# A change to a kernel

A Trainium2 kernel in Tile. Each change is traced through the code before it is run; then its result is given, and at the end why.

## The inputs

The reference program's inputs, by name, type and shape:

~~~text
x: float32 [1, 64, 64, 96]
L0_conv_in_proj_w: float32 [96, 384]
L0_conv_conv_w: float32 [192, 1, 3, 3]
L0_conv_conv_b: float32 [192]
L0_conv_x_proj_w: float32 [192, 38]
L0_conv_dt_proj_w: float32 [6, 192]
L0_conv_dt_proj_b: float32 [192]
L0_conv_A_log: float32 [192, 16]
L0_conv_D_skip: float32 [192]
L0_conv_out_proj_w: float32 [192, 96]
L0_conv_ln_g: float32 [192]
L0_conv_ln_b: float32 [192]
L1_conv_in_proj_w: float32 [384, 96]
L1_conv_conv_w: float32 [192, 1, 3, 3]
L1_conv_conv_b: float32 [192]
L1_conv_x_proj_weight: float32 [4, 38, 192]
L1_conv_dt_projs_weight: float32 [4, 192, 6]
L1_conv_dt_projs_bias: float32 [4, 192]
L1_conv_A_logs: float32 [4, 192, 16]
L1_conv_Ds: float32 [4, 192]
L1_conv_ln_gamma: float32 [192]
L1_conv_ln_beta: float32 [192]
L1_conv_out_proj_w: float32 [96, 192]
~~~

## The kernel

This version passes the check below. Parts that the changes do not touch are left out, as marked.

~~~python
from contextlib import ExitStack
from functools import partial
import concourse.bass as bass
import concourse.tile as tile
from concourse import mybir
from concourse._compat import with_exitstack
from concourse.masks import make_identity
F32 = mybir.dt.float32
BF16 = mybir.dt.bfloat16
AF = mybir.ActivationFunctionType
ALU = mybir.AluOpType
AX = mybir.AxisListType
PSUM = bass.MemoryType.PSUM
DRAM = bass.MemoryType.DRAM
HW = 64
L = HW * HW
# ... lines 17 to 21 left out
TC = 1024
HT = TC // 2
NCH = L // TC
SR = HT // HW
# ... lines 26 to 33 left out
HALF = (slice(0, 64), slice(64, 128))
# ... lines 35 to 47 left out
):
# ... lines 49 to 113 left out
    ) as ldp:
# ... lines 115 to 118 left out
        for g in range(8):
# ... lines 120 to 122 left out
            nc.scalar.copy(
# ... lines 124 to 128 left out
    def columns(t, h, cols):
        return t.rearrange("p (c r w) -> p w c r", c=NCH, w=HW)[:, cols]
    def of_columns(t, h):
        return t.rearrange("p (w c h r) -> p w c h r", c=NCH, h=2, r=SR)[:, :, :, h, :]
    def along(d, t):
        return t[:, ::-1] if d else t
    def scan_weights(l, p, queue):
# ... lines 136 to 142 left out
        for d in range(D):
            r = slice(NB + RK * d, NB + RK * d + RK)
            rr = slice(RK * d, RK * d + RK)
            hi = slice(64 * d, 64 * d + 64)
            c0 = NB + 2 * RK + NS * d
            for half in HALF:
                for to, of in ((slice(0, NC - NS), slice(0, NC - NS)), (slice(NC - NS, NC), slice(c0, c0 + NS))):
                    queue.dma_start(
                        out=w[half, d, 0:2, to],
                        in_=xpw[lp, :, d, of].rearrange("(b p) c -> p b c", b=2),
                    )
                    queue.dma_start(out=w[half, d, 2, to], in_=xpw[lp, hi, 2, of])
# ... lines 155 to 158 left out
                for b, (of, q) in enumerate(((HALF[0], d), (HALF[1], d), (hi, 2))):
                    queue.dma_start(
                        out=v[NC : NC + 1, d, b, half],
                        in_=alb[lp, of, q, NS : NS + 1].rearrange("p o -> o p"),
# ... lines 163 to 210 left out
    def near_scans(weights, later):
        xw, dwb = (v[0] for v in weights[:2])
        WN = 4 * NEAR
        with ExitStack() as sc:
# ... lines 215 to 241 left out
            for T in range(3):
# ... lines 243 to 252 left out
                for h in range(2):
                    pe.matmul(
                        of_columns(ps[:, 1, 0:NEAR], h), wide[h],
                        columns(u[T], h, slice(0, k)), start=True, stop=True,
                    )
                    pe.matmul(
                        of_columns(ps[:, 1, NEAR : 2 * NEAR], 1 - h), wide[h],
                        columns(u[T], h, slice(HW - k, HW))[:, ::-1, ::-1, ::-1],
                        start=True, stop=True,
                    )
                for q, copy in enumerate((act.copy, dve.tensor_copy)):
                    copy(us[:, T, q], ps[:, q, 0 : 2 * NEAR])
# ... lines 265 to 272 left out
            act.copy(xq[:, 0], pj[:, 0])
# ... lines 274 to 319 left out
            def steps_of(T):
                for h, half in enumerate(HALF):
                    act.copy(dt[half, T, h], v[half, T])
# ... lines 323 to 329 left out
            def sums_of(T):
                for h, half in enumerate(HALF):
                    act.copy(S[half, T, h], sums[half, T])
# ... lines 333 to 335 left out
            def reach():
# ... lines 337 to 345 left out
                pe.transpose(Bf[0:1, at : at + 128], most[:, len(kinds), 0:1], ident)
            def reached():
                ps = Bf[0:1, at : at + 128]
# ... lines 349 to 352 left out
            B, cb, at = [], [], 0
            for n, m0, m1 in kinds:
                B.append([])
                t = once.tile([128, m1 - m0, 4 * n], F32, name=f"ncb{n}")
                for m in range(m0, m1):
                    dst = Bf[:, at : at + 4 * n]
                    if n == NEAR:
                        for s in (slice(0, 512), slice(512, WN)):
# ... lines 361 to 368 left out
                    at += 4 * n
# ... lines 370 to 372 left out
                B[-1] = Bf[:, at - 4 * n * (m1 - m0) : at]
# ... lines 374 to 377 left out
            def states(j):
                T, ks = units[j]
                o = 0
                for i in ks:
                    n, m0, m1 = kinds[i]
                    for m in range(m0, m1):
                        yield n, m, slice(o, o + 4 * n)
                        o += 4 * n
            def operands(j):
                T, ks = units[j]
                long = sum(4 * kinds[i][0] * (kinds[i][2] - kinds[i][1]) for i in ks)
# ... lines 389 to 397 left out
                for n, of in {n: None for n, m, s in states(j)}.items():
# ... lines 399 to 412 left out
            def scan(j):
# ... lines 414 to 431 left out
                for i in ks:
                    n, m0, m1 = kinds[i]
                    s = slice(o, o + 4 * n * (m1 - m0))
                    (dve if j == len(units) - 1 else pool).tensor_mul(hc[:, s], h[:, s], cb[i])
                    o = s.stop
            def add(j):
# ... lines 438 to 446 left out
                for n, m, s in states(j):
                    w = min(n, HW)
                    of = hc[:, s].rearrange("p (s k w) -> p k s w", s=4, w=w)
# ... lines 450 to 452 left out
                    for r0, r1 in zip(cuts, cuts[1:]):
                        pe.matmul(
                            blocks[:, r0:r1, :, 0:w], fold2, of[:, r0:r1],
# ... lines 456 to 460 left out
            def sum_up(T):
# ... lines 462 to 467 left out
                nears = [(to.rearrange("p (k w) -> p k w", w=HW), of) for to, of in nears]
                for h, half in enumerate(HALF):
                    for d, cols in enumerate((slice(0, k), slice(HW - k, HW))):
                        of = along(d, ps[half, 2 + d].rearrange("p k w -> p w k")).rearrange(
                            "p w k -> p k w"
                        )
                        of = along(d, of).rearrange("p k (c h r) -> p k c h r", c=NCH, h=2)
                        nears.append((columns(yT[half], h, cols), of[:, :, :, h, :]))
                for to, of in nears:
                    dve.tensor_add(to, of, to)
# ... lines 478 to 508 left out
    GROUPS = [
        (p, d, c if d == 0 else NCH - 1 - c)
        for p in range(2) for d in (1 - p, p) for c in range(NCH)
    ]
    def far_scans(weights):
        xw, dwb, (am, *_) = (v[0] for v in weights)
        with ExitStack() as sc:
# ... lines 516 to 523 left out
            halves = [slice(0, HT), slice(HT, TC)]
            load_exp_ln()
            def chunk(k, p, d, c):
                first = c == (NCH - 1 if d else 0)
                cols = TC // HW
                us = []
                for T in range(3):
                    ps = pps.tile([128, TC], F32, tag="m", name=f"fu{k}_{T}")
                    for h in range(2):
# ... lines 533 to 538 left out
                        for q, s in enumerate(halves):
                            w0 = cols * c + cols // 2 * q
                            nc.tensor.matmul(
                                of_columns(ps[:, s], h), wide[h],
                                columns(u[T], h, slice(w0, w0 + cols // 2)), start=True, stop=True,
                            )
                    t = pre.tile([128, TC], F32, tag=f"us{T}", name=f"fus{k}_{T}")
                    nc.scalar.copy(t, ps)
# ... lines 547 to 554 left out
                nc.scalar.copy(xd[0:NC], ps)
# ... lines 556 to 559 left out
                nc.scalar.copy(B3, xd[0:NB])
                for r, of in ((32, xd), (64, xd), (64, left)):
                    q = slice(r, r + 32)
                    nc.gpsimd.tensor_sub(left[q], of[q], B3[q])
                    nc.gpsimd.tensor_copy(B3[q], left[q])
                for T in range(3):
                    ps = pps.tile([128, TC], F32, tag="m", name=f"fpd{k}_{T}")
# ... lines 567 to 571 left out
                    w, ln, t, dt, du, S = (
                        pre.tile([128, TC], F32, tag=nm, name=f"f{nm}{k}_{T}")
# ... lines 574 to 589 left out
                    nc.scalar.copy(sums[:, T : T + 1], along(d, S)[:, TC - 1 : TC])
                    yp = pps.tile([128, TC], F32, tag="y", name=f"fy{k}_{T}")
                    for m in range(NP):
                        cb, a, b, wt, h = (
                            mn.tile([128, TC], F32, tag=nm, name=f"f{nm}{k}_{T}_{m}")
# ... lines 595 to 597 left out
                        B = pps.tile([128, TC], F32, tag="B", name=f"fB{k}_{T}_{m}")
# ... lines 599 to 610 left out
                        nc.scalar.copy(carry[:, T, m : m + 1], along(d, h)[:, TC - 1 : TC])
# ... lines 612 to 616 left out
                    for h, half in enumerate(HALF):
                        if p == 0:
                            to, of = y[T][half, HT * c : HT * (c + 1)], yp[half, halves[h]]
                        else:
                            to = columns(y[T][half], h, slice(cols * c, cols * (c + 1)))
                            of = of_columns(yp[half], h)
                        nc.vector.tensor_add(to, of, to)
            for k, (p, d, c) in enumerate(GROUPS):
                chunk(k, p, d, c)
    def scans(weights, pps, ready, later):
        xw, dwb, _ = weights
# ... lines 628 to 636 left out
        with ExitStack() as sc:
# ... lines 638 to 643 left out
            halves = [slice(0, HT), slice(HT, TC)]
            state = [{} for _ in GROUPS]
# ... lines 646 to 648 left out
            room = [(nm, [128, HT], F32, 1) for nm in ("w", "ln")]
            room += [("turn", [128, HT // 2], F32, 1)]
            room += [(f"{nm}{T}", [128, HT], F32, 1) for nm in ("sp", "su") for T in range(3)]
            room += [("BT", [128, 8, NS], F32, 2)]
            room += [(f"duT{e}", [128, 2, 3, 64], F32, 1) for e in range(4)]
            room += [("B3", [NB, TC], BF16, 3)]
            for tag, shape, kind, bufs in room:
                pre.tile(shape, kind, tag=tag, name=f"{tag}room", bufs=bufs)
# ... lines 657 to 660 left out
            def views(t, c):
                k = SR // 2
# ... lines 663 to 668 left out
            def prelude(k):
# ... lines 670 to 672 left out
                def turn(T):
                    t = pre.tile([128, HT // 2], F32, tag="turn", name=f"turn{k}_{T}")
                    v = views(u[T], c)[1][0]
                    t3 = t.rearrange("p (r w) -> p r w", w=HW)
                    act.copy(t3, v)
                    act.copy(v[:, :, ::-1], t3)
                def project(h):
                    ps = me["pj", h] = spare(f"pj{k}_{h}", tags[h])
# ... lines 681 to 685 left out
                def projected(h):
                    act.copy(xd[0:NC, halves[h]], me["pj", h][0:NC])
                def first_part(h):
                    if h == 0:
                        me["B3"] = pre.tile([NB, TC], BF16, tag="B3", name=f"B3{k}", bufs=3)
                    act.copy(me["B3"][:, halves[h]], me["pj", h][0:NB])
# ... lines 692 to 696 left out
                def next_part(part, h):
                    q = slice(0, 64 - 32 * part)
                    act.copy(me["B3"][q, halves[h]], me["pj", h][q])
# ... lines 700 to 709 left out
                def tokens_B_out():
                    t = me["BT"] = pre.tile([128, 8, NS], F32, tag="BT", name=f"BT{k}", bufs=2)
                    act.copy(
# ... lines 713 to 716 left out
                def tokens_du(e):
                    ps = me["ps"] = me["tu", e] = spare(
                        f"tu{k}_{e}", "v" if k else ("y2", "v", "b0", "b1")[e]
# ... lines 720 to 725 left out
                def tokens_du_out(e):
                    t = me["duT", e] = pre.tile(
                        [128, 2, 3, 64], F32, tag=f"duT{e}", name=f"duT{k}_{e}"
                    )
                    copy = act.copy if k or e < 2 else dve.tensor_copy
                    copy(t, me["tu", e][:, 0:384].rearrange("p (b h c) -> p h b c", h=2, c=64))
                def delta(T):
                    def begin():
                        ps = me["pd", T] = spare(f"pd{k}_{T}", tags[2 + T])
# ... lines 735 to 739 left out
                    def new(nm, own):
                        t = me[nm, T] = pre.tile(
                            [128, HT], F32, tag=f"{nm}{T}" if own else nm, name=f"{nm}{k}_{T}"
# ... lines 743 to 760 left out
                    def whole():
# ... lines 762 to 786 left out
                    return [
                        begin, absolute, positive, exponent, logarithm, plus, missed,
                        found, whole, times,
                    ]
                def spread(T):
                    for nm, of in (("dt", "sp"), ("du", "su")):
                        t = me[nm, T] = pre.tile(
                            [128, TC], F32, tag=f"{nm}{T}", name=f"{nm}{k}_{T}"
                        )
                        queue = sp if k or nm == "dt" else pool
                        both(t.rearrange("p (h t) -> p h t", h=2), me[of, T], queue)
# ... lines 798 to 806 left out
                at = {
# ... lines 808 to 810 left out
                for h in range(2):
                    o = at[h]
# ... lines 813 to 821 left out
                steps += zip(at[2:], (rows, tokens_B, tokens_B_out))
# ... lines 823 to 880 left out
            def products(k):
# ... lines 882 to 886 left out
                for i, (slot, counts) in enumerate(turns):
# ... lines 888 to 890 left out
                    for s, count in enumerate(counts):
                        steps += [
                            (slot + s + 0.1, lambda i=i, at=at: product(k, i, *at))
                            for at in todo[:count]
# ... lines 895 to 897 left out
            def product(k, i, e, h, n, engine=act):
                me = state[k]
                if (h, n) == (0, 0):
                    me["bT", i, e] = mn.tile(
                        [128, 2, 3, 2, 64], F32, tag="bT", name=f"bT{k}_{i}{e}", bufs=7
# ... lines 903 to 908 left out
            def in_psum(c, ready):
                r = ready["r", c] = pps.tile([128, HT], F32, tag="y0", name=f"r{c}")
                act.copy(r, chunk(u[0], c))
            def early_norms():
                steps = []
                squares = [chunk(u[T], 0) for T in range(3)]
                for c, lead, at, end in ((3, 0, 3, 9), (2, 4, 9, 15), (1, 12, 15, 21)):
                    me, mean = {}, chunk(u[1], c)
                    def average(me, c, of, T, what):
                        if T == 0:
                            me[what] = spare(f"{what}{c}")
                        pe.matmul(me[what], pos, of[T], start=(T == 0), stop=(T == 2))
                    def keep(me, mean):
                        act.copy(mean, me["em"])
# ... lines 923 to 929 left out
                    of = [chunk(y[T], c) for T in range(3)]
                    for T in range(3):
                        steps += [
                            (lead + T, partial(average, me, c, of, T, "em")),
                            (at + 2 * T, partial(centre, T, c, mean)),
                            (at + 2 * T + 1, partial(square, T, c)),
                            (end + T, partial(average, me, c, squares, T, "ev")),
                        ]
                    steps += [(lead + 2.5, partial(keep, me, mean)), (end + 2.5, partial(root, me, c))]
                me, of = {}, [chunk(y[T], 0) for T in range(3)]
                for T, at in enumerate((24, 26, 28)):
                    steps += [(at, partial(average, me, 0, of, T, "em"))]
                steps += [(28, lambda: ready.update(mean=me["em"]))]
                steps += [(23.2, partial(in_psum, 3, ready))]
                return [(PER * (len(GROUPS) - 1) + at, step) for at, step in steps]
# ... lines 945 to 951 left out
            def fetch_c(k, m):
                cb = state[k]["C", m] = mn.tile([128, TC], F32, tag="cb", name=f"cb{k}_{m}")
# ... lines 954 to 986 left out
            def stage_s(j):
# ... lines 988 to 990 left out
                first = 0 if d == 0 else NCH - 1
# ... lines 992 to 995 left out
            def stage_k(j):
                k, T, m = units[j]
                p, d, c = GROUPS[k]
                if c != (NCH - 1 if d == 0 else 0):
                    act.copy(carry[:, T, m : m + 1], along(d, live["h", j])[:, TC - 1 : TC])
# ... lines 1001 to 1012 left out
                        pe.matmul(f(ps), ident, view, start=(q == 0), stop=False)
                ps = live["y", T]
                for h, half in enumerate(HALF):
                    pe.matmul(
                        ps[half], fold[:, 0:64], v[:, halves[h]], start=False, stop=(m == NP - 1)
                    )
            def stage_y(j):
                k, T, m = units[j]
                p, d, c = GROUPS[k]
                if m == NP - 1:
                    ps = live.pop(("y", T))
                    parts = [(chunk(y[T], c), lambda s: s)] if (p, d) != (1, 1) else views(y[T], c)
                    for view, f in parts:
                        act.copy(view, f(ps))
            steps = [
                (PER * (k - 1) + slot, n, step)
                for k in range(len(GROUPS)) for n, (slot, step) in enumerate(prelude(k))
            ]
            steps += [(at, len(steps) + n, step) for n, (at, step) in enumerate(early_norms())]
            steps.sort(key=lambda at: at[:2])
            def unit(step, at):
                if 0 <= at < N:
                    step(at)
            for j in range(N + LAG + 2):
                for ahead, odd in ((4, 0), (1, 1)):
                    k, i = divmod(j + ahead, PER)
                    if i % 6 == 0 and 0 <= k < len(GROUPS):
                        fetch_c(k, i // 3 + odd)
                unit(stage_B if j % 2 else stage_t, j + 1)
                while early and early[0][0] < j + 1:
                    early.pop(0)[1]()
                unit(stage_a, j + 2)
                if j % 2 == 0:
                    unit(stage_b, j)
                unit(stage_r, j - LAG)
                unit(stage_s, j)
                unit(stage_k, j - 1)
                unit(stage_y, j - LAG - 1)
                unit(stage_c, j - 1)
                while steps and steps[0][0] < j + 1:
                    steps.pop(0)[2]()
    def start_y(mul, ds, T, s=slice(0, L // 2)):
        mul(y[T][:, s], u[T][:, s], ds[:, T : T + 1])
    def head(l, xT, w):
        ipw_s, v, ds = w["ipw"], w["v"], w["ds"]
        with ExitStack() as sc:
            cv = sc.enter_context(tc.tile_pool(name=f"cv{l}", bufs=1, reuse_waits="tile"))
            cw = sc.enter_context(tc.tile_pool(name=f"cw{l}", bufs=4, reuse_waits="tile"))
            cvp = sc.enter_context(tc.tile_pool(name=f"cvp{l}", bufs=1, space=PSUM, reuse_waits="tile"))
            pad = [cv.tile([128, NCH, SR + 2, HW + 2], F32, name=f"pad{l}_{b}") for b in range(3)]
            for t in pad:
                pool.memset(t[:, :, :, 0:1], 0.0)
                pool.memset(t[:, :, :, HW + 1 : HW + 2], 0.0)
                pool.memset(t[HALF[0], 0, 0, 1 : HW + 1], 0.0)
                pool.memset(t[HALF[1], NCH - 1, SR + 1, 1 : HW + 1], 0.0)
            diag = cv.tile([128, 9, 128], F32, name=f"diag{l}")
            for k in range(9):
                act.mul(diag[:, k, :], ident, v[:, 2, V_CW + k : V_CW + k + 1])
            gst = cv.tile([DM, 7], F32, name=f"gst{l}")
            gm, rs = gst[:, 2:3], gst[:, 5:6]
            dve.bn_aggr(gst[:, 0:2], w["st"].rearrange("p a b -> p (a b)"))
            W2 = HW + 2
            def room(name, tag):
                return cvp.tile([128, HT], F32, tag=f"p{tag}", name=name)
            small = room(f"pm{l}", 0)
            pe.matmul(small[0:DM, 0:1], gav, gst[:, 0:1], start=True, stop=True)
            dve.tensor_copy(gm, small[0:DM, 0:1])
            dve.tensor_sub(gst[:, 3:4], gst[:, 0:1], gm)
            dve.tensor_mul(gst[:, 3:4], gst[:, 3:4], gst[:, 3:4])
            dve.tensor_add(gst[:, 4:5], gst[:, 3:4], gst[:, 1:2])
            pe.matmul(small[0:DM, 1:2], gav, gst[:, 4:5], start=True, stop=True)
            act.activation(rs, small[0:DM, 1:2], AF.Ln, bias=eps5[0:DM])
            act.activation(rs, rs, AF.Exp, scale=-0.5)
            ws = cv.tile([DM + 1, 2 * DI], F32, name=f"ws{l}")
            low = cv.tile([DM, DM + 1], F32, name=f"low{l}")
            pool.memset(low, 0.0)
            dve.scalar_tensor_tensor(low[:, DM:], gm, -1.0, rs, ALU.mult, ALU.mult)
            offset = room(f"of{l}", 1)[0 : DM + 1, 0 : 2 * DI]
            pe.matmul(offset, low, ipw_s, start=True, stop=True)
            dve.tensor_scalar_mul(ws[0:DM], ipw_s, rs)
# ... lines 1093 to 1099 stand in the diff
                        ps[half], ws[:, 64 * b : 64 * b + 64], xT[:, g * 512 : (g + 1) * 512],
# ... lines 1101 to 1107 stand in the diff
                )
            def borders(b):
                t, n = pad[b], NCH - 1
                row = slice(1, HW + 1)
                h0, h1 = HALF
                sp.dma_start(out=t[h1, :, 0, row], in_=t[h0, :, SR, row])
                sp.dma_start(out=t[h0, 1:, 0, row], in_=t[h1, :n, SR, row])
# ... lines 1115 to 1121 stand in the diff
                        ps[half], ws[:, DI + 64 * b : DI + 64 * b + 64],
                        xT[:, g * 512 : (g + 1) * 512], start=True, stop=True,
                    )
            def gated(b, c):
                sz = cw.tile([128, HT], F32, tag="sz", name=f"sz{l}_{b}_{c}", bufs=8)
                act.activation(sz, live.pop(("z", b, c)), AF.Silu)
                sp.dma_start(out=szd[l][b, :, HT * c : HT * (c + 1)], in_=sz)
            taps = [(i, j) for i in (1, 0, 2) for j in range(3)]
            def weight(b, i, j):
                k = V_CW + 3 * i + j
                return v[:, b, k : k + 1]
            def source(b, s, i, j):
                return pad[b][:, s, i : i + SR, j : j + HW]
            def silu(b, cut, of):
                act.activation(
                    u[b][:, cut].rearrange("p (c r w) -> p c r w", r=SR, w=HW), of(), AF.Silu,
                    bias=v[:, b, V_CB : V_CB + 1],
                )
            def whole(of):
# ... lines 1141 to 1147 stand in the diff
                    source(b, c, i, j), start=(k == 0), stop=(k == 8),
# ... lines 1149 to 1162 stand in the diff
                else:
                    dve.scalar_tensor_tensor(acc, of, wk, acc, ALU.mult, ALU.add)
            def tap_act(b, c, k):
                t = cw.tile(
                    [128, HT], F32, tag="tap" if k else "sum", name=f"tap{l}_{b}_{c}_{k}",
                    bufs=3 if k else 2,
                )
                live["tap" if k else "sum", b, c, k] = t
                act.mul(t.rearrange("p (r w) -> p r w", w=HW), source(b, c, *taps[k]), weight(b, *taps[k]))
            def tap_pool(b, c, k):
                acc = live["sum", b, c, 0]
                pool.tensor_add(acc, acc, live.pop(("tap", b, c, k)))
# ... lines 1175 to 1230 stand in the diff
        with ExitStack() as sc:
            fin = sc.enter_context(tc.tile_pool(name=f"fin{l}", bufs=3, reuse_waits="tile"))
            fps = sc.enter_context(tc.tile_pool(name=f"fps{l}", bufs=2, space=PSUM, reuse_waits="tile"))
            order = range(NCH - 1, -1, -1)
            sz = {}
            for c in order:
                for T in range(3):
                    t = sz[c, T] = fin.tile(
                        [128, HT], F32, tag=f"sz{T}", name=f"szt{l}_{c}_{T}", bufs=4
                    )
                    nc.sync.dma_start(out=t, in_=szd[l][T, :, HT * c : HT * (c + 1)])
                cut = slice(TC * c, TC * (c + 1))
                nc.sync.dma_start(out=xT[:, cut], in_=xs[:, cut])
            live = {}
            def centre(c):
                cut = slice(HT * c, HT * (c + 1))
                pm = fps.tile([128, HT], F32, tag="m", name=f"m_{l}_{c}")
                for T in range(3):
                    nc.tensor.matmul(pm, pos, y[T][:, cut], start=(T == 0), stop=(T == 2))
                for T in range(3):
                    nc.vector.tensor_sub(y[T][:, cut], y[T][:, cut], pm)
                    sq = live[c, T] = fin.tile([128, HT], F32, tag=f"sq{T}", name=f"sq{l}_{c}_{T}")
                    nc.scalar.activation(sq, y[T][:, cut], AF.Square)
            def scale(c):
                cut = slice(HT * c, HT * (c + 1))
                pv = fps.tile([128, HT], F32, tag="v", name=f"v_{l}_{c}", bufs=1)
                for T in range(3):
                    nc.tensor.matmul(pv, pos, live[c, T], start=(T == 0), stop=(T == 2))
                rstd = live[c] = fin.tile([128, HT], F32, tag="rstd", name=f"rstd{l}_{c}")
                if c == order[0]:
                    load_exp_ln()
                nc.scalar.activation(rstd, pv, AF.Ln, bias=eps5)
                nc.scalar.activation(rstd, rstd, AF.Exp, scale=-0.5)
            def gated(c):
                cut = slice(HT * c, HT * (c + 1))
                rstd = live.pop(c)
                for T in range(3):
                    q = live[c, T] = fin.tile([128, HT], F32, tag=f"g{T}", name=f"g{l}_{c}_{T}")
                    gain, bias = v[:, T, V_G : V_G + 1], v[:, T, V_B : V_B + 1]
                    nc.vector.scalar_tensor_tensor(
                        q, y[T][:, cut], gain, rstd, ALU.mult, ALU.mult
                    )
                    nc.vector.scalar_tensor_tensor(q, q, bias, sz[c, T], ALU.add, ALU.mult)
            def project(c):
                gs = [live.pop((c, T)) for T in range(3)]
                po = fps.tile([DM, 2, HT], F32, tag="o", name=f"o{l}_{c}")
                for T in range(3):
                    for h, half in enumerate(HALF):
                        nc.tensor.matmul(
                            po[:, h], op[half, T, :], gs[T][half], start=(T == 0), stop=(T == 2)
                        )
                for h in range(2):
                    g = 2 * c + h
                    cut = slice(g * 512, (g + 1) * 512)
                    nc.vector.tensor_add(xT[:, cut], po[:, h], xT[:, cut])
                    nc.vector.bn_stats(w["next"][:, g, :], xT[:, cut])
                    nc.sync.dma_start(out=xs[:, cut], in_=xT[:, cut])
            steps = (centre, lambda c: (scale(c), gated(c)), project)
            for i in range(NCH + len(steps) - 1):
                for lag, step in enumerate(steps):
                    if 0 <= i - lag < NCH:
                        step(order[i - lag])
    def last_tail(w, xT, pps, ready):
        op, v = w["op"], w["v"]
        with ExitStack() as sc:
            fin = sc.enter_context(tc.tile_pool(name="fin1", bufs=1, reuse_waits="tile"))
            order = range(NCH - 1, -1, -1)
            blocks = range(3)
            sz, live = {}, dict(ready)
            def cut(c):
                return slice(HT * c, HT * (c + 1))
            for c in order:
                for T in blocks:
                    sz[c, T] = fin.tile([128, HT], F32, tag=f"sz{c}{T}", name=f"szt{c}_{T}")
            for c in order:
                for T in blocks:
                    sp.dma_start(out=sz[c, T], in_=szd[1][T, :, cut(c)])
                xc = slice(TC * c, TC * (c + 1))
                sp.dma_start(out=xT[:, xc], in_=xs[:, xc])
            def gain(T):
# ... lines 1311 to 1322 left out
            def root(c):
                r = live["r", c] = pps.tile([128, HT], F32, tag="y0", name=f"r{c}")
                if c:
                    act.copy(r, u[0][:, cut(c)])
# ... lines 1327 to 1331 left out
            def result(c, T):
                q = live["g", c, T] = fin.tile(
                    [128, HT], F32, tag=f"g{T}", name=f"g{c}_{T}", bufs=3
# ... lines 1335 to 1347 left out
            def gated(c, T):
# ... lines 1349 to 1374 left out
            def tokens(c):
                for h in range(2):
# ... lines 1377 to 1379 left out
                    for j in range(4):
                        t = slice(g * HT + 128 * j, g * HT + 128 * (j + 1))
                        pe.transpose(pt[:, j], xT[:, t], ident[0:DM, 0:DM])
                    ob = fin.tile([128, 4, DM], F32, tag="ob", name=f"ob{g}", bufs=4)
                    (dve.tensor_copy if g == 1 else act.copy)(ob, pt)
# ... lines 1385 to 1390 left out
            for T in (0, 1):
                gated(3, T)
            scaled(3, 2)
            root(2)
            gated(3, 2)
            scaled(2, 0)
            gated(2, 0)
# ... lines 1398 to 1408 left out
            gated(2, 1)
# ... lines 1410 to 1417 left out
            gated(1, 0)
# ... lines 1419 to 1425 left out
            for T in (0, 1):
                gated(0, T)
# ... lines 1428 to 1465 left out
def _packed(inputs):
# ... lines 1467 to 1492 left out
    lo, hi = slice(0, 128), slice(128, DI)
    for l in range(2):
        for p in range(2):
            for d in range(2):
                xw, dw, al, bi = direction(l, 2 * p + d)
                for T, rows, ch in ((d, lo, lo), (2, slice(64 * d, 64 * d + 64), hi)):
# ... lines 1499 to 1531 left out
~~~

## The check

Each version is built for the chip and then run in the instruction-level simulator with its race detector on. The run must end, and the outputs must be finite and agree with the reference within bounds. A version can fail by a data race, a semaphore race, a deadlock, NaN or inf, wrong values, a read of memory that it has not written, or a refusal by the build. The simulator fills memory that was never written with NaN and refuses most reads of bytes that still belong to an earlier tile. Tile gives a tile its slot at its first write; tiles of one tag take their slots in the order in which the code first writes them, while other ready work may be reordered; a deadlock over slots is found when the kernel is built.

## Change 1, to the kernel above

~~~diff
--- before.py
+++ after.py
@@ -1093,7 +1093,7 @@
             dve.tensor_copy(ws[DM:], offset[DM:])
             live = {}
             def project(b, c):
-                ps = live["in", b, c] = room(f"in{l}_{b}_{c}", c % 2)
+                ps = live["in", b, c] = room(f"in{l}_{b}_{c}", (c + c // 2) % 2)
                 for h, half in enumerate(HALF):
                     g = 2 * c + h
                     pe.matmul(
@@ -1101,7 +1101,7 @@
                         start=True, stop=True,
                     )
             def padded(b, c):
-                copy = dve.tensor_copy if (b, c) in ((0, 2), (0, 1)) else act.copy
+                copy = dve.tensor_copy if (b, c) == (1, 2) else act.copy
                 copy(
                     pad[b][:, c, 1 : SR + 1, 1 : HW + 1],
                     live.pop(("in", b, c)).rearrange("p (r w) -> p r w", w=HW),
@@ -1115,7 +1115,7 @@
                 sp.dma_start(out=t[h0, :, SR + 1, row], in_=t[h1, :, 1, row])
                 sp.dma_start(out=t[h1, :n, SR + 1, row], in_=t[h0, 1:, 1, row])
             def gate(b, c):
-                ps = live["z", b, c] = room(f"z{l}_{b}_{c}", 1)
+                ps = live["z", b, c] = room(f"z{l}_{b}_{c}", c % 2)
                 for h, half in enumerate(HALF):
                     g = 2 * c + h
                     pe.matmul(
@@ -1141,7 +1141,7 @@
                 return live.pop(of).rearrange("p (c r w) -> p c r w", c=1, w=HW)
             def tap_pe(b, c, k):
                 if k == 0:
-                    live["cp", c] = room(f"cp{l}_{b}_{c}", 0)
+                    live["cp", c] = room(f"cp{l}_{b}_{c}", c % 2)
                 i, j = taps[k]
                 pe.matmul(
                     live["cp", c].rearrange("p (r w) -> p r w", w=HW), diag[:, 3 * i + j, :],
@@ -1149,14 +1149,14 @@
                 )
             def tap_dve(b, c, k):
                 i, j = taps[k]
-                o = i * W2 + j
+                o, n = i * W2 + j, 1 if b == 2 else 2
                 if k == 0:
                     live["acc", b, c] = cvp.tile(
                         [128, 3 * HT], F32, tag="acc", name=f"acc{l}_{b}_{c}", bufs=2
-                    )[:, 0 : 2 * SR * W2]
+                    )[:, 0 : n * SR * W2]
                 acc = live["acc", b, c]
-                acc = acc.rearrange("p (c t) -> p c t", c=2)[:, :, 0 : SR * W2 - 2]
-                of = pad[b].rearrange("p c r w -> p c (r w)")[:, c : c + 2, o : o + SR * W2 - 2]
+                acc = acc.rearrange("p (c t) -> p c t", c=n)[:, :, 0 : SR * W2 - 2]
+                of = pad[b].rearrange("p c r w -> p c (r w)")[:, c : c + n, o : o + SR * W2 - 2]
                 wk = weight(b, i, j)
                 if k == 0:
                     dve.tensor_scalar_mul(acc, of, wk)
@@ -1175,56 +1175,51 @@
             steps = []
             def at(t, step, *args):
                 steps.append((t, len(steps), partial(step, *args)))
-            t = 0.0
-            for b, order in ((0, (2, 3, 1, 0)), (2, (3, 2, 1, 0)), (1, (3, 2, 1, 0))):
-                for c in order:
+            t = 2.5
+            for b in (1, 0, 2):
+                for c in (2, 3, 1, 0) if b == 1 else (3, 2, 0, 1):
                     at(t, project, b, c)
-                    at(t + 1.0, padded, b, c)
-                    t += 1.0
-                at(t + 0.05, borders, b)
-            for n in range(39):
-                c, k = divmod(n * 9 // 13, 9)
-                if n * 9 % 13 < 9:
+                    at(t + 1.6, padded, b, c)
+                    t += 1.15
+                at(t + 0.5, borders, b)
+            for c in (3, 2):
+                for k in range(9):
                     at(t, tap_pe, 2, c, k)
-                    if k == 8:
-                        at(t + 1.0, silu, 2, slice(HT * c, HT * (c + 1)), partial(whole, ("cp", c)))
-                else:
-                    z = n - (n * 9 // 13 + 1)
-                    at(t, gate, z // NCH, z % NCH)
-                    at(t + 0.95, gated, z // NCH, z % NCH)
-                t += 0.87
-            t = 2.6
+                    t += 0.95
+                at(t + 0.3, silu, 2, slice(HT * c, HT * (c + 1)), partial(whole, ("cp", c)))
+            for b in range(3):
+                for c in range(NCH):
+                    at(t, gate, b, c)
+                    at(t + 1.3, gated, b, c)
+                    t += 1.06
+            t = 6.3
             for b, c, k0, k1 in (
-                (0, 2, 0, 3), (0, 0, 0, 3), (0, 2, 3, 9), (0, 0, 3, 9), (1, 0, 0, 9)
+                (1, 2, 0, 3), (1, 0, 0, 3), (1, 2, 3, 9), (1, 0, 3, 9), (0, 0, 0, 9), (2, 0, 0, 9)
             ):
+                n = 1 if b == 2 else 2
                 for k in range(k0, k1):
                     at(t, tap_dve, b, c, k)
-                    t += 1.35
+                    t += 0.77 if b == 2 else 1.33
                 if k1 == 9:
                     at(
-                        t + 0.1, silu, b, slice(HT * c, HT * (c + 2)),
+                        t + 0.1, silu, b, slice(HT * c, HT * (c + n)),
                         lambda b=b, c=c: live.pop(("acc", b, c)).rearrange(
                             "p (c r w) -> p c r w", r=SR, w=W2
                         )[:, :, :, 0:HW],
                     )
-            t = 6.6
-            for b, c, k0, k1 in (
-                (2, 3, 0, 3), (1, 3, 0, 3), (2, 3, 3, 9), (1, 3, 3, 9), (1, 2, 0, 9)
-            ):
-                for k in range(k0, k1):
-                    if k == 0 and (b, c) == (1, 3):
-                        t = 10.6
+            t = 10.6
+            for b, c in ((0, 3), (0, 2), (2, 1)):
+                for k in range(9):
                     at(t - 1.5, tap_act, b, c, k)
                     if k:
-                        at(t, tap_pool, b, c, k)
-                        t += 1.33
-                if k1 == 9:
-                    at(t + 0.1, silu, b, slice(HT * c, HT * (c + 1)), partial(whole, ("sum", b, c, 0)))
+                        at(t + 0.01, tap_pool, b, c, k)
+                        t += 1.29
+                at(t + 0.1, silu, b, slice(HT * c, HT * (c + 1)), partial(whole, ("sum", b, c, 0)))
             for _, _, step in sorted(steps, key=lambda at: at[:2]):
                 step()
             return [
                 partial(start_y, pool.tensor_scalar_mul, ds, b, slice(HT * c, HT * (c + 2)))
-                for b, c in ((2, 2), (0, 2), (1, 2), (2, 0), (0, 0), (1, 0))
+                for b, c in ((1, 2), (1, 0), (2, 2), (0, 2), (0, 0), (2, 0))
             ]
     def tail(l, w, xT):
         op, v = w["op"], w["v"]
~~~

### Trace

1. Hunks in order.
 - `project`: PSUM tag becomes `(c + c // 2) % 2`, so c=0,1,2,3 give p0,p1,p1,p0.
 - `padded`: only (1,2) is copied by DVE, the rest by ACT.
 - `gate`: tag p(c%2) instead of p1.
 - `tap_pe`: tag p(c%2) instead of p0.
 - `tap_dve`: `n` is 1 for b==2, else 2; it sizes the `acc` view and the `pad` slice.
 - Schedule: new times for projections, borders, PE taps, gates, DVE taps, ACT/Pool taps and SiLUs.
 - The returned `start_y` list is reordered, with the same six (b, c) pairs.

2. Constants. HT = 512, HW = 64, SR = 8, NCH = 4, W2 = 66. `pad[b]` is [128, 4, 10, 66]. `taps` is (1,0),(1,1),(1,2),(0,0),(0,1),(0,2),(2,0),(2,1),(2,2). Thus k = 0..2 read rows 1..8 only, k = 3..5 read rows 0..7, and k = 6..8 read rows 2..9. The steps are emitted in order of time, so that order is the program order from which Tile derives its dependencies.

3. Do the project tags collide? The b=1 order (2,3,1,0) gives p1,p0,p1,p0; the orders (3,2,0,1) give p0,p1,p0,p1. Within a block, the same tag returns after 2.30 and `padded` comes at 1.60, so the read is emitted first. At the seam, project(1,0) is at 5.95 on p0 with its copy at 7.55, while project(0,3) takes p0 at 7.10. The matmul that needs the slot is emitted before the copy that frees it. That copy needs project(1,0)'s matmuls, not project(0,3), and runs on ACT, so it may go ahead. There is no cycle.

4. Other tag seams. Projection b=2 runs at 11.70, 12.85, 14.00, 15.15. tap_pe(2,3,0) takes p1 at 16.30, while padded(2,1) frees p1 at 16.75. The copy does not depend on that tap, so this is only a wait. PE taps for c=3 end before 24.85, and those for c=2 (p0) end before 33.40, with SiLU at 33.70. gate(0,0) takes p0 at 33.40; the SiLU of cp(2) depends on taps already emitted, so this closes too. Gates then alternate p0/p1: reuse comes after 2.12 and `gated` at 1.30.

5. PSUM space. p0 and p1 take one bank each, and `acc` is [128, 1536] fp32, three banks, times two slots: 8 banks, unchanged. Each chunk projection is 512 fp32 columns, one bank.

6. `tap_dve` with n=1. `acc` is cut to 528 columns, viewed as (1, 528), and 526 are used. The input is `pad[2]` flattened to rows of 660; the largest o is 134, and 134 + 526 = 660, the exact end. The SiLU view reads at most 7*66 + 63 = 525, the last written column. For n=2 the largest column is 528 + 525 = 1053 of 1056. Shapes agree.

7. Accumulator lifetimes. acc(1,2) starts at 6.30, acc(1,0) at 10.29. The SiLU of (1,2) is at 22.36 and of (1,0) at 30.34. acc(0,0) starts at 30.24 in the slot freed by (1,2). acc(2,0) starts at 42.21, after (1,0) was read. The two slots suffice.

8. Coverage. b=1: DVE for pairs 2-3 and 0-1. b=0: DVE for 0-1, ACT/Pool for 3 and 2. b=2: PE for 3 and 2, ACT/Pool for 1, DVE for 0. All twelve chunks are produced once.

9. Who writes the halo rows? `pool.memset` writes columns 0 and 65 everywhere, row 0 of chunk 0 on the first half, and row 9 of chunk 3 on the second half. `padded` writes rows 1..8. Every other row 0 and row 9, columns 1..64, comes only from `borders(b)`, so each tap with k ≥ 3 must be emitted after it.

10. Times of `borders`, from `at(t + 0.5, borders, b)`:
 - b=1: t = 2.5 + 4*1.15 = 7.10, so 7.60; last `padded` 7.55.
 - b=0: t = 11.70, so 12.20; last `padded` 10.55 + 1.60 = 12.15.
 - b=2: t = 16.30, so 16.80; last `padded` 16.75.
 Each follows its own copies.

11. DVE taps against them. (1,2) k=0 is at 6.30, with padded(1,2) at 4.10 and padded(1,3) at 5.25. (1,2) k=3 is at 14.28, after 7.60. (1,0) k=0 is at 10.29, after 7.55. (0,0) and (2,0) start at 30.24 and 42.21. All are ordered.

12. PE taps. (2,3) k=0 at 16.30 precedes borders(2) at 16.80, but reads rows 1..8 of chunk 3, copied at 13.30. k=3 is at 19.15, after the borders. This is sound.

13. ACT taps, `t = 10.6`, `at(t - 1.5, tap_act, b, c, k)`, with t advancing only when k is nonzero. For (0,3): k=0 at 9.10, k=1 at 9.10, then t=11.89 and k=2 at 10.39, then t=13.18 and k=3 at 11.68, then t=14.47 and k=4 at 12.97. padded(0,3) is at 8.70, so k=0..2 are fine. Is k=3 after borders(0)? 11.68 is less than 12.20: it is not.

14. What that tap reads. `source(0, 3, 0, 0)` is `pad[0][:, 3, 0:8, 0:64]`. Row 0, columns 1..63, of chunk 3 belongs on the first half to `t[h0, 1:, 0, row]` and on the second to `t[h1, :, 0, row]`, both DMAs in `borders(0)`. No memset reaches them, since `HALF[0], 0, 0` is chunk 0 only. Could Tile move the DMA forward? Its dependencies follow program order: the read traced first makes the DMA a later write over a read, so the DMA waits for the tap. The wrong order is fixed on every schedule.

15. Contents. `pad` is a fresh tile in pool `cv`, opened by the head. Those bytes were never written under this tile; they hold either the NaN fill or bytes of an earlier tile. `act.mul` would carry them into the k=3 "tap" tile, and `tap_pool` into the sum.

16. Remaining places. (0,2) starts at 20.92 − 1.5 = 19.42 and (2,1) at 31.24 − 1.5 = 29.74, both past their borders. `start_y` is emitted after every step, so its new order reads finished `u`.

17. Weighing. The tag inversions in steps 3 and 4 resolve as waits. The certain fault is tap_act(0,3,3) at 11.68 reading row 0, which borders(0) writes at 12.20. It occurs in the first head, on every schedule. Any NaN would be its consequence; the forecast is a read of memory that this tile never wrote.

Verdict before the run: it reads memory that it has not written, or goes out of bounds (chance of passing: 4 in 100).

### Result

The version read memory that it had not written, or went out of bounds.

~~~text
RuntimeError: Attempt to read data for sbuf tensor pad0_0_254 (id: 46) accessed memory that's potentially conflicting with
  - xt3_135 (line 116, id: 33)
~~~

## Trying a fix

Steps 13 and 14 found it: `pad0_0_254` is `pad[0]` of layer 0, whose row 0 `tap_act(0, 3, 3)` reads at 11.68, before `borders(0)` at 12.20; `xt3_135` is the earlier tile still on those bytes. That tap has to follow the borders.

~~~diff
--- before.py
+++ after.py
@@ -1208,5 +1208,5 @@
                         )[:, :, :, 0:HW],
                     )
-            t = 10.6
+            t = 11.2
             for b, c in ((0, 3), (0, 2), (2, 1)):
                 for k in range(9):
~~~

With 11.2 the k=3 tap of (0, 3) is emitted at 11.2 + 2 * 1.29 - 1.5 = 12.28, after `borders(0)` at 12.20. All ACT and Pool taps shift together by 0.6, so the tap and sum slots turn over as before, and no space total changes. The (0, 2) and (2, 1) taps start at 20.02 and 30.34, past their borders. What remains is a fault hidden behind this one, perhaps at the PSUM seams, though the build accepted those. Chance of passing: 88 in 100.

The patched version passed the check.

The pass confirms that this order was the fault; the patched version was not run on a chip. The patch cures it, with a margin of 0.08. It also emits the other taps of (0, 3) and both later ACT and Pool groups 0.6 later, though they needed no delay. The 1.5 in `at(t - 1.5, tap_act, b, c, k)` is another place: by the same count, less than 0.98 would put tap 3 after the borders (not run).

## Why change 1 failed

The code's rule is that a tap with k ≥ 3 must be emitted after `borders(b)`, since dependencies follow the order of emission.

The first kernel was protected by its split `(2, 3, 0, 3), (1, 3, 0, 3)`: tap 3 of (2, 3) fell at 13.26 − 1.5 = 11.76, after its borders at 8.05. Without the split it would have fallen at 7.76.

By the code, a chip would be harmed: leftover bytes would enter the convolution sum (not run).

The trace in hindsight. The trace's forecast was right. Steps 13 and 14 decided it. Step 15 left open whether the bytes were the NaN fill or an earlier tile's; the message settles that for the earlier tile. The pass of the patched version, which keeps the same tags and the same one-chunk accumulator, settles in the simulator the waits of steps 3 and 4 and the bounds of step 6. The trace named no second fault, and none showed.

To carry over. When a static schedule of numbered times is retimed, compare the time of each step that reads a region with the times of all the steps that fill it, since the emission order fixes the dependency. Here that includes the first tap of every block that leaves the interior rows.
